# A change to a kernel

A Trainium2 kernel in raw Bass. Each change is traced through the code before it is run; then its result is given, and at the end why.

## The inputs

The reference program's inputs, by name, type and shape:

~~~text
x: float32 [4, 512, 1024]
ctx_4096: float32 [4, 64, 1024]
mask_BxS2_ik0: int32 [4, 64]
L0_xattn_lora_B: float32 [8, 1024, 64]
L0_xattn_router_W: float32 [8, 1024]
L0_xattn_router_b: float32 [8]
L1_xattn_Wq: float32 [1024, 1024]
L1_xattn_bq: float32 [1024]
L1_xattn_Wk: float32 [1024, 1024]
L1_xattn_bk: float32 [1024]
L1_xattn_Wv: float32 [1024, 1024]
L1_xattn_bv: float32 [1024]
L1_xattn_Wo: float32 [1024, 1024]
L1_xattn_bo: float32 [1024]
L1_xattn_ln_g: float32 [1024]
L1_xattn_ln_b: float32 [1024]
~~~

## The kernel

This version passes the check below. Parts that the changes do not touch are left out, as marked.

~~~python
from contextlib import ExitStack
import concourse.bass as bass
from concourse import mybir
F32 = mybir.dt.float32
F32R = mybir.dt.float32r
I32 = mybir.dt.int32
U8 = mybir.dt.uint8
ALU = mybir.AluOpType
ACT = mybir.ActivationFunctionType
AX_X = mybir.AxisListType.X
P = 128
NB = 4
TOK = 512
TT = TOK // P
H = 1024
HALF = H // 2
KC = H // P
NH = 32
HD = H // NH
HPC = P // HD
V = 64
# ... lines 22 to 28 stand in the diff
LORA_SCALE = 32.0 / R
FAR = 3.0e38
# ... lines 31 to 33 left out
CTX_PARTS = (slice(0, 1), slice(1, 2), slice(2, 4), slice(4, 8))
U = 256
TU = U // P
UNITS = NB * TOK // U
CHUNKS = UNITS * KC
TILES = NB * TOK // P
GROUPS = 2 * TILES
# ... lines 41 to 47 stand in the diff
AT_B = AT_ACT + 32768
AT_X = AT_B + 32768
AT_U = AT_X + 16384
AT_U_SB = AT_U + 16384
AT_SIGN = AT_U_SB + 4096
AT_FINITE = AT_SIGN + 8192
AT_H_T = AT_FINITE + 1024
AT_HN = AT_H_T + 6144
# ... lines 56 to 62 stand in the diff
       + [("V", k) for k in range(KC)] + [("Q", k) for k in Q_FIRST])
PLACE = {what: n for n, what in enumerate(SEQ)}
# ... lines 65 to 67 left out
def slot_of(what, k):
    return k if what == "Q" or (what == "V" and k < 2) else 5 + k % 3
def leave(i, g, part):
    return [("exit_high", i, g, part), ("exit_low", i, g, part)]
# ... lines 72 to 77 stand in the diff
    out += [("half", 0, 0), ("context_in", 0), ("half", 0, 1), ("keys", 0)]
    for n in range(1, HALVED):
# ... lines 80 to 99 stand in the diff
        for n, k in enumerate(Q_FIRST if i == 0 else range(KC)):
            out += [("query", i, 0, k)] + beside[i].get(n, [])
            if i == NB - 1 and n == 1:
                return out
        out += leave(i, 0, 0) + leave(i, 0, 1)
# ... lines 105 to 116 stand in the diff
        out += [("query", i, 1, KC - 1)] + leave(i, 1, 0) + [held]
        if late:
# ... lines 119 to 122 left out
def second_phase():
    last = NB - 1
    left = {s: [("query", last, 0, s + 2)] for s in range(6)}
    left[0] += [("flush", last, KC - 1)]
    left[4] += [("exit_high", last, 0, 0)]
    left[5] += [("exit_low", last, 0, 0)] + leave(last, 0, 1)
# ... lines 129 to 135 left out
def run(stages):
    for what, *index in first_phase() + [("zero",)] + second_phase():
        if what in stages:
            stages[what](*index)
# ... lines 140 to 144 left out
def wait(eng, sem, value):
    if value > 0:
        eng.wait_ge(sem, value)
# ... lines 148 to 150 left out
def xattn_kernel(nc, xT, ctxT, mask, BT, rW, rb, WqT, WkT, WvT, biases, WoT, ln_g, ln_b, out):
    x_v = xT.rearrange("b (k p) t -> b k p t", p=P)
# ... lines 153 to 157 left out
    k_d = nc.dram_tensor("keys", (2, NB, P, KC, V), F32, kind="Internal").ap()
    v_d = nc.dram_tensor("values", (2, NB * V, H), F32, kind="Internal").ap()
# ... lines 160 to 162 left out
    v_heads = v_d.rearrange("l (b v) (c g s d) -> l b g s v c d", v=V, g=2, s=2, d=HD)
    out_v = out.rearrange("b (t p) n -> (b t) p n", p=P)
    with ExitStack() as ctx:
        def sb(name, shape, dt=F32):
            return ctx.enter_context(nc.sbuf_tensor(name, shape, dt))
        def at(name, shape, offset, dt=F32):
            return nc.alloc_sbuf_tensor_at(name, shape, dt, offset=offset)
        def sem(name):
            return ctx.enter_context(nc.semaphore(name))
        ident = sb("ident", [P, P])
        bias_c = sb("bias_c", [P, 4, KC])
        bq_c, bk_c, bv_c, bo_c = (bias_c[:, k, :] for k in range(4))
        rw_c = sb("rw_c", [P, KC, NR])
        eps_c = sb("eps_c", [P, 1])
        mask_f = sb("mask_f", [P, NB, V])
# ... lines 178 to 189 stand in the diff
        stats = sb("stats", [P, 2, 6])
        last_stats = sb("last_stats", [P, 4, 6])
        mv = sb("mv", [P, 2])
        log_var = sb("log_var", [P, 1])
        guess = sb("guess", [P, 1])
        nudge = sb("nudge", [P, 1])
        rstd = sb("rstd", [P, 1])
        offset = sb("offset", [P, 1])
        assert nc.sbuf_base <= BASE
        w_hi = at("w_hi", [P, KC, H], AT_W_HI, F32R)
        w_lo = at("w_lo", [P, KC, H], AT_W_LO, F32R)
        act_hi = at("act_hi", [P, KC, TOK], AT_ACT, F32R)
        act_lo = at("act_lo", [P, KC, TOK], AT_ACT + 16384, F32R)
        b_hi = at("b_hi", [P, RC, H], AT_B, F32R)
        b_lo = at("b_lo", [P, RC, H], AT_B + 16384, F32R)
# ... lines 205 to 226 stand in the diff
        vbd = at("vbd", [P, KC, 2, P], AT_B + 16384, F32R)
        cx_raw = [at(f"cx_raw{k}", [P, 2, U], AT_B + 24576 + 2048 * k) for k in range(2)]
# ... lines 229 to 232 left out
        s_sb = [at(f"s_sb{k}", [P, TU * HPC, V], AT_U + 2048 * k) for k in range(4)]
        p_hi = [at(f"p_hi{k}", [P, 2, U], AT_U + 8192 + 2048 * k, F32R) for k in range(2)]
        p_lo = [at(f"p_lo{k}", [P, 2, U], AT_U + 12288 + 2048 * k, F32R) for k in range(2)]
        qb = [at(f"qb{k}", [P, 2, U], AT_U_SB + 2048 * k, F32R) for k in range(4)]
        wo_at = [(AT_STAGE, AT_STAGE + 4096), (AT_SIGN + 4096, AT_FINITE)] + [
# ... lines 238 to 242 left out
        lb_b = at("lb_b", [P, H], AT_QS + 4096)
        ps = ctx.enter_context(nc.psum_tensor("ps", [P, 8, 512], F32))
# ... lines 245 to 258 stand in the diff
        half_in = [[sem(f"half_in{n}{half}") for half in range(2)] for n in range(HALVED)]
        half_hi, half_lo = sem("half_hi"), sem("half_lo")
        stage_hi, stage_lo = sem("stage_hi"), sem("stage_lo")
        ctxhi_done, ctxlo_done, a_step, mask_step = sem("ctxhi_done"), sem("ctxlo_done"), sem("a_step"), sem("mask_step")
        k_mm, k_bank, k_copied, v_mm = sem("k_mm"), sem("k_bank"), sem("k_copied"), sem("v_mm")
# ... lines 264 to 271 stand in the diff
        h_shifted, hn_copied = sem("h_shifted"), sem("hn_copied")
        hn_stored = [sem(f"hn_stored{k}") for k in range(2)]
# ... lines 274 to 293 left out
        gain_done, out_ready = sem("gain_done"), sem("out_ready")
        last_gain, last_out = sem("last_gain"), sem("last_out")
# ... lines 296 to 301 stand in the diff
        def tile_at(s, c_tile, shift):
            return 2 * (s // KC - shift) + c_tile
        block = ctx.enter_context(nc.Block())
        @block.sync
        def _(sp):
# ... lines 307 to 313 left out
                    load_weight(BEHIND[n])
            def load_half(n, half):
# ... lines 316 to 322 stand in the diff
            load_context(0)
            load_half(0, 1)
# ... lines 325 to 331 left out
            sp.dma_start(rw_c[:], rW).then_inc(rw_in, 16)
            for c in range(KC):
                load_x(0, c)
            load_weight(5)
# ... lines 336 to 341 stand in the diff
                    load_behind(n)
            def split(n):
                load_behind(n)
            def key_parts(b):
                sp.wait_ge(klo_done, b + 1)
                for l, part in enumerate((k_hi[b][:], k_lo[:, b, :, :])):
                    sp.dma_start(k_d[l, b], part.bitcast(F32)).then_inc(k_stored, 16)
            def values_out():
# ... lines 350 to 355 left out
            def rows(i, c):
# ... lines 357 to 366 left out
            def flush(i, c):
# ... lines 368 to 381 left out
            def output_weight_in():
# ... lines 383 to 399 left out
            def load_keys(b, half, cs):
                for l in range(2):
                    for j in range(HPC if b or l == 0 else 0):
                        rows = slice(HD * j, HD * j + HD)
                        sp.dma_start(kbd[l][rows, j, cs, :].bitcast(F32), k_d[l, b, rows, cs, :]).then_inc(k_in[half], 16)
            def load_values(b, half):
                cs = slice(4 * half, 4 * half + 4)
# ... lines 407 to 412 left out
            def load_q(n):
                u, c = n // KC, n % KC
                a = KC * (u // 2) + c
                wait(sp, s_mm, n - 3)
                sp.wait_ge(q_stored[a % 4], 16 * (a // 4 + 1))
                sp.dma_start(qb[n % 4][:].bitcast(F32), q_d[u // 2, c, :, :, U * (u % 2):U * (u % 2) + U]).then_inc(q_in[n % 4], 16)
            def zero():
# ... lines 420 to 426 stand in the diff
                load_keys(0, 0, slice(0, KC))
# ... lines 428 to 430 left out
            def load_res(n):
                wait(sp, out_stored[n % 4], 16 * (n // 4))
                sp.dma_start(z_sb[n % 4][:], h_tiles[n]).then_inc(res_in[n % 4], 16)
            def store_out(n):
# ... lines 435 to 437 left out
                else:
                    for half in range(2):
                        cols = slice(half * HALF, (half + 1) * HALF)
                        sp.wait_ge(last_out, half + 1)
                        sp.dma_start(out_v[n, :, cols], z_sb[n % 4][:, cols]).then_inc(out_stored[n % 4], 16)
            def step(s):
# ... lines 444 to 489 left out
        def _(pe):
            def three(dst, pairs, first=True, last=True):
                n = len(pairs)
                for j, (lh, ll, rh, rl) in enumerate(pairs):
                    pe.matmul(dst, lh, rh, start=(first and j == 0), stop=False)
                    pe.matmul(dst, lh, rl, start=False, stop=False)
                    mm = pe.matmul(dst, ll, rh, start=False, stop=(last and j == n - 1))
                return mm
# ... lines 498 to 500 left out
            def keys(k):
# ... lines 502 to 508 left out
                for side in range(2):
# ... lines 510 to 517 left out
                    elif side == 0:
                        pe.wait_ge(stage_lo, PLACE["K", k] + 1)
                    for c in chunks:
# ... lines 521 to 524 left out
                        mm = pe.matmul(ps_k[c], weight(w_lo, c), ctx_hi[:, k, :], start=False, stop=closes)
                        if closes:
                            mm.then_inc(k_bank, 1)
                if k < KC - 1:
                    mm.then_inc(k_mm, 1)
            def values(k):
                slot = slot_of("V", k)
                pe.wait_ge(stage_lo, PLACE["V", k] + 1)
                for g in range(4):
                    t, cols = g // 2, slice(g % 2 * HALF, (g % 2 + 1) * HALF)
                    if k == 0:
                        pe.wait_ge(k_copied, 2 * g + 2)
                    rows = slice(t * P, (t + 1) * P)
# ... lines 538 to 573 stand in the diff
                    first, last = k == Q_FIRST[0], k == Q_FIRST[-1]
                else:
                    first, last = k == 0, k == KC - 1
                if g == 0:
                    pe.wait_ge(hlo_done, KC * i + k + 1)
                for _, j in exits(i, g, 0) + exits(i, g, 1) if last else enumerate(range(4)):
                    if first:
# ... lines 581 to 584 left out
                    cols = slice((4 * g + j) * P, (4 * g + j + 1) * P)
                    mm = three(ps_q[j], [(w_hi[:, k, cols], w_lo[:, k, cols], act_hi[:, k, :], act_lo[:, k, :])],
                               first=first, last=last)
                    if last:
                        mm.then_inc(q_mm, 1)
                if not last:
                    mm.then_inc(block_mm, 1)
            def pair(n, k):
                for j in range(2):
# ... lines 594 to 596 left out
                    cols = slice(c * P, (c + 1) * P)
                    mm = three(ps_q[2 + j], [(w_hi[:, k, cols], w_lo[:, k, cols], act_hi[:, k, :], act_lo[:, k, :])],
                               first=(k == 0), last=(k == KC - 1))
# ... lines 600 to 603 left out
            def scores(n):
# ... lines 605 to 613 left out
                for t in range(TU):
                    rows = slice(t * P, (t + 1) * P)
                    mm = three(ps_s[c % 2][:, t * HPC * V:(t + 1) * HPC * V].rearrange("p (h v) -> p h v", v=V),
                               [(qb[n % 4][:, 0, rows], qb[n % 4][:, 1, rows], kbd[0][:, :, c, :], kbd[1][:, :, c, :])])
                mm.then_inc(s_mm, 1)
            def p_transposed(n):
# ... lines 620 to 622 left out
                for g in range(2):
                    for t in range(TU):
                        mm = pe.transpose(ps_t[c % 2][:, g, t * P:(t + 1) * P],
# ... lines 626 to 628 left out
            def context(n):
# ... lines 630 to 635 left out
                for g in range(2):
                    pe.matmul(ps_v[c % 2][:, g, :], vbd[:, c, g, :], p_hi[c % 2][:, g, :], start=True, stop=False)
                    mm = pe.matmul(ps_v[c % 2][:, g, :], vbd[:, c, g, :], p_lo[c % 2][:, g, :], start=False, stop=True)
                mm.then_inc(pv_mm, 1)
            def projection(o, part):
# ... lines 641 to 645 left out
                rows, cols = slice(t * P, (t + 1) * P), slice(half * HALF, (half + 1) * HALF)
                for k in range(4 * part, 4 * part + 4):
# ... lines 648 to 651 left out
                    mm = three(ps_o[half], [(cx_hi[u][:, k, rows], cx_lo[u][:, k, rows], wo_hi[k][:, cols], wo_lo[k][:, cols])],
                               first=(k == 0), last=(k == KC - 1))
                if part == 1:
                    mm.then_inc(o_mm, 1)
            def last_projection(quarter):
                u, rows, cols = (UNITS - 1) % 2, slice((TU - 1) * P, TU * P), slice(HALF + quarter * U, HALF + quarter * U + U)
# ... lines 658 to 661 left out
                three((ps_o[1], ps_s[0])[quarter][:, 0:U], [(cx_hi[u][:, k, rows], cx_lo[u][:, k, rows], wo_hi[k][:, cols], wo_lo[k][:, cols])
                                                            for k in range(KC)]).then_inc(o_mm, 1)
            def step(s):
# ... lines 665 to 671 left out
                elif live(o, GROUPS):
# ... lines 673 to 679 stand in the diff
            dve.memset(act_hi[:, 0, :].bitcast(F32), 0.0).then_inc(warm_set, 1)
            def context_in(part):
                ks = CTX_PARTS[part]
                dve.wait_ge(ctxhi_done, part + 1)
                dve.tensor_tensor(ctx_lo[:, ks, :], ctx_t[:, ks, :], ctx_hi[:, ks, :], ALU.subtract).then_inc(ctxlo_done, 1)
            def adapter():
# ... lines 686 to 695 stand in the diff
                dve.wait_ge((half_hi, stage_hi)[side], n + 1)
                dve.tensor_tensor(w_lo[:, s, cols], stage[n][:, cols], w_hi[:, s, cols], ALU.subtract).then_inc((half_lo, stage_lo)[side], 1)
            def split(n):
                dve.wait_ge(stage_hi, n + 1)
                dve.tensor_tensor(split_part({"B": b_lo, "W": w_lo}, n), stage[LANDS[n]][:],
                                  split_part({"B": b_hi, "W": w_hi}, n), ALU.subtract).then_inc(stage_lo, 1)
            def key_parts(b):
                dve.wait_ge(khi_done, b + 1)
                dve.tensor_tensor(k_lo[:, b, :, :], k_full[:, b, :, :], k_hi[b][:], ALU.subtract).then_inc(klo_done, 1)
            def values_out():
                for g in range(4):
                    dve.wait_ge(vhi_done, g + 1)
                    dve.tensor_tensor(kv_sb[g][:, 1, :], ps_q[g], kv_sb[g][:, 0, :], ALU.subtract).then_inc(vlo_done, 1)
            def mask_addend():
                flat = mask_f[:].rearrange("p b v -> p (b v)")
                dve.wait_ge(mask_in, 16)
                dve.tensor_scalar(flat, mask_i[:], 0.0, None, ALU.not_equal).then_inc(mask_step, 1)
                dve.wait_ge(mask_step, 1)
                dve.tensor_reduce(n_set[:], mask_f[:], AX_X, ALU.add).then_inc(mask_step, 1)
                dve.wait_ge(mask_step, 2)
                dve.reciprocal(n_inv[:], n_set[:]).then_inc(mask_step, 1)
                dve.tensor_scalar(flat, mask_i[:], 0.0, FAR, ALU.is_equal, ALU.mult).then_inc(mask_step, 1)
                dve.wait_ge(mask_step, 4)
# ... lines 719 to 749 stand in the diff
            def rows(i, c):
# ... lines 751 to 753 left out
                wait(dve, hn_stored[j % 2], 16 * P // B * (j // 2))
                dve.transpose(hn_sb[j % 2][:, :, m % 2, :], h_t[m % 3][:].rearrange("p (t n) -> p t n", n=B)).then_inc(hn_copied, 1)
            def update(i, c):
                m = KC * i + c
                t_c = x_sb[:, c, :]
                if c:
                    h_low(m - 1)
                dve.wait_ge(up_mm, m + 1)
                dve.scalar_tensor_tensor(t_c, ps_up[c % 2], LORA_SCALE, t_c, ALU.mult, ALU.add).then_inc(t_ready, 1)
                wait(dve, edge_ready, m - 1)
                wait(dve, h_ready, m - 1)
                dve.wait_ge(t_ready, m + 1)
                dve.tensor_scalar(finite[m % 2][:], t_c, 0.0, 0.0, ALU.mult, ALU.is_equal).then_inc(f_ready, 1)
                dve.tensor_scalar(bound[m % 2][:], t_c, EDGE, -EDGE, ALU.min, ALU.max).then_inc(bound_ready, 1)
            def select(i, c):
                m = KC * i + c
                dve.wait_ge(bound_ready, m + 1)
                wait(dve, hn_copied, m - 2)
# ... lines 772 to 776 left out
            def last_low(i):
                h_low(KC * i + KC - 1)
            def flush(i, c):
# ... lines 780 to 854 left out
            def step(s):
# ... lines 856 to 869 left out
                for at_c, n in ((2, tile_at(s, 0, 2)), (6, tile_at(s, 1, 2))):
# ... lines 871 to 877 stand in the diff
            dve.wait_ge(gain_in, 32)
            dve.wait_ge(ag_done, TILES)
            for cols in halves:
                dve.scalar_tensor_tensor(z_sb[3][:, cols], z_sb[3][:, cols], mv[:, 0:1], g_b[:, cols],
                                         ALU.subtract, ALU.mult).then_inc(last_gain, 1)
            dve.wait_ge(last_gain, 2)
            dve.wait_ge(rstd_done, TILES)
            for cols in halves:
                dve.scalar_tensor_tensor(z_sb[3][:, cols], z_sb[3][:, cols], rstd[:, 0:1], lb_b[:, cols],
                                         ALU.mult, ALU.add).then_inc(last_out, 1)
        @block.scalar
        def _(act):
            act.preload_act_table_set("natural_log_exp_and_others")
            def context_in(part):
                ks = CTX_PARTS[part]
                act.wait_ge(ctx_in[part], 16)
                act.activation(ctx_hi[:, ks, :], ctx_t[:, ks, :], ACT.Copy).then_inc(ctxhi_done, 1)
            def half(n, side):
                cols = slice(side * HALF, (side + 1) * HALF)
                act.wait_ge(half_in[n][side], 16)
                wait(act, k_mm, n - 2)
                act.activation(w_hi[:, slot_of("K", n), cols], stage[n][:, cols], ACT.Copy).then_inc((half_hi, stage_hi)[side], 1)
            def split(n):
                what, k = SEQ[n]
                act.wait_ge(stage_in[LANDS[n]], 16 * LANDED[n])
                if what == "K":
                    wait(act, k_mm, k - 2)
                if what == "V" and k in (2, 3):
                    act.wait_ge(k_mm, k + 4)
                if what == "V" and k == 4:
                    act.wait_ge(k_bank, 4)
                if what == "V" and k >= 5:
                    act.wait_ge(v_mm, k - 2)
                if what == "Q" and k < 2:
                    act.wait_ge(v_mm, k + 1)
                if what == "Q" and k in (2, 3):
                    for j in (2 * k - 4, 2 * k - 3):
                        act.wait_ge(v_stored[j], 32)
                if what == "Q" and k >= 4:
                    act.wait_ge(v_mm, KC)
                act.activation(split_part({"B": b_hi, "W": w_hi}, n), stage[LANDS[n]][:], ACT.Copy).then_inc(stage_hi, 1)
            def keys_out():
                act.wait_ge(small_in, 16)
                act.wait_ge(stage_lo, PLACE["B", RC - 1] + 1)
                for c in range(KC):
                    act.wait_ge(k_bank, c // 2 + 1)
                    act.activation(k_full[:, :, c, :], ps_k[c].rearrange("p (b v) -> p b v", v=V), ACT.Identity,
                                   bias=bk_c[:, c:c + 1]).then_inc(k_copied, 1)
# ... lines 926 to 947 stand in the diff
            def flush(i, c):
                if c == KC - 2:
                    add_bias(KC * i + KC - 1)
            def select(i, c):
# ... lines 952 to 954 left out
                if m == KC - 2:
                    values_out()
# ... lines 957 to 961 left out
                act.activation(act_hi[:, c, :], h_t[m % 3][:], ACT.Copy).then_inc(hhi_done, 1)
            def q_high(n, bank, place):
                c = n % KC
                act.wait_ge(q_mm, place + 1)
                wait(act, q_stored[n % 4], 16 * (n // 4))
# ... lines 967 to 979 left out
            def zero():
                act.wait_ge(k_stored, 32 * NB)
                act.wait_ge(zeroed, 2)
                for j in range(HPC):
                    rows = slice(HD * j, HD * j + HD)
# ... lines 985 to 1011 left out
            def inverse_deviation(n):
# ... lines 1013 to 1015 left out
                wait(act, rstd_done, n)
                act.activation(guess[:], log_var[:], ACT.Exp, scale=-0.5).then_inc(guess_done, 1)
# ... lines 1018 to 1023 left out
            def step(s):
# ... lines 1025 to 1033 left out
                for at_c, stage_, n in ((2, inverse_deviation, tile_at(s, 0, 2)), (4, normalise, tile_at(s, 0, 2)),
                                        (6, inverse_deviation, tile_at(s, 1, 2)), (0, normalise, tile_at(s, 1, 3))):
# ... lines 1036 to 1057 stand in the diff
                    pool.memset(z[:].bitcast(F32), 0.0).then_inc(zeroed, 1)
            def normalise_p(n):
                c = n % KC
                pool.wait_ge(inv_done, n + 1)
                pool.tensor_tensor(s_sb[c % 4][:], s_sb[c % 4][:],
                                   s_inv[c % 2][:].unsqueeze(2).to_broadcast([P, TU * HPC, V]), ALU.mult).then_inc(p_ready, 1)
            def subtract_min(n):
# ... lines 1065 to 1067 left out
                pool.tensor_tensor(rest, rest, s_min[c % 2][:, ACT_HEADS:].unsqueeze(2).to_broadcast(
                    [P, TU * HPC - ACT_HEADS, V]), ALU.subtract).then_inc(sub_done, 1)
            def newton(n):
                pool.wait_ge(guess_done, n + 1)
                pool.tensor_scalar(nudge[:], mv[:, 1:2], EPS, guess[:, 0:1], ALU.add, ALU.mult).then_inc(nudge_done, 1)
                pool.wait_ge(nudge_done, 3 * n + 1)
                pool.tensor_scalar(nudge[:], nudge[:], guess[:, 0:1], -0.5, ALU.mult, ALU.mult).then_inc(nudge_done, 1)
                pool.wait_ge(nudge_done, 3 * n + 2)
                pool.tensor_scalar(nudge[:], nudge[:], 1.5, None, ALU.add).then_inc(nudge_done, 1)
                pool.wait_ge(nudge_done, 3 * n + 3)
                wait(pool, norm_done, n)
                pool.tensor_tensor(rstd[:], nudge[:], guess[:], ALU.mult).then_inc(rstd_done, 1)
# ... lines 1080 to 1087 left out
            def gain(n, half):
                cols = slice(half * HALF, (half + 1) * HALF)
# ... lines 1090 to 1092 left out
                pool.tensor_tensor(z_sb[n % 4][:, cols], z_sb[n % 4][:, cols], g_b[:, cols], ALU.mult).then_inc(gain_done, 1)
            def shift(n, half):
                cols = slice(half * HALF, (half + 1) * HALF)
                pool.wait_ge(gain_done, 2 * n + half + 1)
                pool.tensor_tensor(z_sb[n % 4][:, cols], z_sb[n % 4][:, cols], lb_b[:, cols], ALU.add).then_inc(out_ready, 1)
            def step(s):
# ... lines 1099 to 1108 left out
                for at_c, stage_, n, half in (
# ... lines 1110 to 1113 left out
                    if c == at_c and live(n, TILES - 1):
# ... lines 1115 to 1121 stand in the diff
    import concourse.bacc as bacc
    from concourse.bass_utils import run_bass_kernel_spmd
# ... lines 1124 to 1126 left out
    def by_blocks(a):
        a = np.asarray(a)
        return a.reshape(*a.shape[:-1], P // B, KC, B).swapaxes(-3, -2).reshape(a.shape)
    def by_halves(a):
        return np.asarray(a).reshape(KC, 2, P // 2)[:, ::-1].reshape(H)
    arrays = {
        "xT": lay(by_blocks(x), 0, 2, 1),
        "ctxT": lay(by_blocks(ctx_4096).reshape(NB * V, H), 1, 0),
        "mask": lay(mask_BxS2_ik0),
        "BT": lay(by_blocks(np.asarray(L0_xattn_lora_B).swapaxes(1, 2))).reshape(NR * R, H),
        "rW": lay(by_blocks(L0_xattn_router_W).reshape(NR, KC, P), 2, 1, 0), "rb": lay(L0_xattn_router_b),
# ... lines 1138 to 1149 left out
~~~

## The check

Each version is built for the chip and then run in the instruction-level simulator with its race detector on. The run must end, and the outputs must be finite and agree with the reference within bounds. A version can fail by a data race, a semaphore race, a deadlock, NaN or inf, wrong values, a read of memory that it has not written, or a refusal by the build. The simulator fills memory that was never written with NaN and refuses most reads of bytes that still belong to an earlier tile. The race detector takes semaphore waits and drains, with what follows from them, as order. Queue order serves between TensorE's matmuls and transposes, except in the row-tile case below; on another engine it does not order a compute instruction's write after an earlier compute instruction's read, whatever the distance. It also counts as data races, when nothing orders them, two engines on one PSUM bank and 32-partition quadrant, reads included; two matmuls from different row tiles of one tiling mode into one bank and quadrant; and two Pool instructions in which different Q7 cores both read or both write the same 16 partitions, the cores being counted from each operand's start partition. A wait on an engine's compute instruction covers its earlier compute instructions. Most reads of SBUF or PSUM bytes last written under another tensor's name are refused, padding included.

## Change 1, to the kernel above

~~~diff
--- before.py
+++ after.py
@@ -22,7 +22,9 @@
 R = 64
 NR = 8
 RC = NR * R // P
-LOG = R + NR
+LOW = R - NR
+QUAD = slice(96, 128)
+ROUTER = R + LOW - QUAD.start
 B = 32
 BLOCKS = TOK // B
 SCALE = float(HD) ** -0.5
@@ -41,7 +43,7 @@
 STEPS = CHUNKS + 22
 ACT_HEADS = 4
 EXPS = ACT_HEADS + 1
-BASE = 6144
+BASE = 4608
 AT_W_HI = BASE
 AT_W_LO = AT_W_HI + 32768
 AT_ACT = AT_W_LO + 32768
@@ -56,7 +58,7 @@
 AT_QS = AT_HN + 8192
 AT_STAGE = AT_QS + 8192
 AT_A_RHS = AT_STAGE + 16384
-AT_WO_SB = AT_A_RHS + 2304
+AT_WO_SB = AT_A_RHS + 4096
 Q_FIRST = (0, 1, 5, 4, 6, 7, 2, 3)
 HALVED = 4
 SEQ = ([("K", k) for k in range(KC)] + [("B", k) for k in range(RC)]
@@ -72,6 +74,8 @@
 def first_phase():
     def split(what, *ks):
         return [("split", PLACE[what, k]) for k in ks]
+    def tokens(i, *ks):
+        return [("tokens", i, k) for k in ks]
     def up(i, c, between=(), ahead=()):
         return ([("rows", i, c - 2)] if c >= 2 else []) + [*ahead, ("update", i, c), *between, ("select", i, c)]
     out = []
@@ -80,20 +84,23 @@
         out += [("context_in", n)] if n < HALVED - 1 else []
         out += [("half", n, 0), ("half", n, 1), ("keys", n)]
     out += [("context_in", HALVED - 1)]
-    out += split("K", 4) + [("adapter",), ("keys", 4)] + split("K", 5, 6, 7) + split("B", 0, 1)
-    out += [("route", 0), ("keys", 5)] + split("B", 2, 3) + [("keys", 6), ("expand", 0, 0)] + split("V", 0)
-    out += [("keys", 7), ("keys_out",), ("expand", 0, 1)] + split("V", 1) + [("values", 0)] + split("V", 2) + [("mask_in",)]
+    out += split("K", 4) + [("adapter",), ("keys", 4)] + tokens(0, *range(KC)) + split("K", 5, 6)
+    out += [("route", 0), ("keys", 5)] + split("K", 7) + split("B", 0, 1) + [("keys", 6)] + split("B", 2, 3)
+    out += [("keys", 7), ("keys_out",), ("expand", 0)] + split("V", 0, 1) + [("values", 0)] + split("V", 2)
     for c in range(KC - 1):
         out += up(0, c, split("V", c + 3) if c + 3 < KC else split("Q", c + 3 - KC)) + [("values", c + 1)]
     out += [("values_out",)] + up(0, 7, split("Q", 5, 4))
-    beside = {0: {1: [("last_low", 0)] + split("Q", 6, 7) + [("flush", 0, 6), ("key_parts", 0)], 2: [("flush", 0, 7), ("key_parts", 1)],
-                  3: split("Q", 2) + [("mask",), ("key_parts", 2)], 4: split("Q", 3) + [("key_parts", 3)], 5: [("route", 1)]}}
+    beside = {0: {0: [("mask_in",)],
+                  1: [("last_low", 0)] + split("Q", 6, 7) + [("flush", 0, 6), ("key_parts", 0)], 2: [("flush", 0, 7), ("key_parts", 1)],
+                  3: split("Q", 2) + [("mask",), ("key_parts", 2)], 4: split("Q", 3) + tokens(1, 0, 1, 2),
+                  5: [("key_parts", 3)] + tokens(1, 3, 4, 5), 6: tokens(1, 6, 7) + [("route", 1)]}}
     for i in range(1, NB):
         beside[i] = {n: [("last_low", i)] * (n == 1) + [("flush", i, 5 + n)] * (n in (1, 2)) for n in range(KC)}
         if i < NB - 1:
-            beside[i][3] += [("route", i + 1)]
-            beside[i][5] += [("expand", i + 1, 0)]
-            beside[i][6] += [("expand", i + 1, 1)]
+            beside[i][1] += tokens(i + 1, 0, 1, 2)
+            beside[i][2] += tokens(i + 1, 3, 4, 5)
+            beside[i][3] += tokens(i + 1, 6, 7) + [("route", i + 1)]
+            beside[i][5] += [("expand", i + 1)]
             for n in range(KC - 1):
                 beside[i][n] += [("output_weight", KC * (i - 1) + n)]
     for i in range(NB):
@@ -105,12 +112,10 @@
         if 0 < i < NB - 1:
             out += [("output_weight", KC * i - 1)]
         late = 1 if i == 0 else 0
-        if i == 0:
-            out += [("expand", 1, 0)]
         for k in range(KC - 1):
             out += [("query", i, 1, k)]
             if k == 0 and i == 0:
-                out += [("expand", 1, 1), ("output_weight_in",)]
+                out += [("expand", 1), ("output_weight_in",)]
             if k >= late:
                 out += up(i + 1, k - late)
         held = out.pop()
@@ -178,12 +183,10 @@
         n_set = sb("n_set", [P, NB])
         n_inv = sb("n_inv", [P, NB])
         rb_b = sb("rb_b", [P, NR])
-        a_sb = sb("a_sb", [P, TT, R])
-        lg = sb("lg", [P, TT, NR])
-        lg_max = sb("lg_max", [P, TT])
-        lg_sum = sb("lg_sum", [P, TT])
-        lg_inv = sb("lg_inv", [P, TT])
-        w_sb = sb("w_sb", [P, TT, NR])
+        lg_max = sb("lg_max", [P, BLOCKS])
+        lg_sum = sb("lg_sum", [P, BLOCKS])
+        lg_inv = sb("lg_inv", [P, BLOCKS])
+        choose = sb("choose", [P, P], F32R)
         s_min = [sb(f"s_min{k}", [P, TU * HPC]) for k in range(2)]
         s_sum = [sb(f"s_sum{k}", [P, TU * HPC]) for k in range(2)]
         s_inv = [sb(f"s_inv{k}", [P, TU * HPC]) for k in range(2)]
@@ -205,22 +208,32 @@
         x_sb = at("x_sb", [P, KC, TOK], AT_X)
         u_hi = at("u_hi", [P, RC, TOK], AT_U, F32R)
         u_lo = at("u_lo", [P, RC, TOK], AT_U + 8192, F32R)
-        u_sb = [at(f"u_sb{k}", [P, NR, R], AT_U_SB + 2048 * k) for k in range(2)]
+        u_f = [at(f"u_f{k}", [P, TOK], AT_U_SB + 2048 * k) for k in range(2)]
+        x_hi = [at(f"x_hi{k}", [P, TOK], AT_U + 4096 * k, F32R) for k in range(3)]
+        x_lo = [at(f"x_lo{k}", [P, TOK], AT_U + 4096 * k + 2048, F32R) for k in range(3)]
+        w_rows = at("w_rows", [P, TOK], AT_U + 12288, F32R)
+        a_t = at("a_t", [P, TOK], AT_U + 14336)
+        lg = at("lg", [P, BLOCKS, NR], AT_U)
+        w_split = at("w_split", [P, BLOCKS, RC, 4], AT_U + 2048, F32R)
+        lg_blocks = at("lg_blocks", [P, BLOCKS, B], AT_U_SB)
+        w_blocks = at("w_blocks", [P, BLOCKS, B], AT_U_SB + 2048)
+        w_turned = at("w_turned", [P, TOK], AT_U_SB)
         bound = [at(f"bound{k}", [P, TOK], AT_SIGN + 2048 * k) for k in range(2)]
         finite = [at(f"finite{k}", [P, TOK], AT_FINITE + 512 * k, U8) for k in range(2)]
         h_t = [at(f"h_t{k}", [P, TOK], AT_H_T + 2048 * k) for k in range(3)]
         hn_sb = [at(f"hn_sb{k}", [P, BLOCKS, 2, B], AT_HN + 4096 * k) for k in range(2)]
         q_sb = [at(f"q_sb{k}", [P, 2, TOK], AT_QS + 4096 * k if k < 2 else AT_STAGE + 4096 * k, F32R) for k in range(4)]
         stage = [at(f"stage{k}", [P, H], AT_STAGE + 4096 * k if k < 4 else AT_QS + 4096 * (k - 4)) for k in range(6)]
-        a_rhs = at("a_rhs", [P, KC, LOG], AT_A_RHS)
+        a_w = [at("a_w0", [P, KC, P], AT_A_RHS, F32R), at("a_w1", [P, KC, P], AT_SIGN + 4096, F32R)]
+        a_sum = at("a_sum", [P, KC, R], AT_U_SB)
         ctx_t = at("ctx_t", [P, KC, NB * V], AT_U)
         ctx_hi = at("ctx_hi", [P, KC, NB * V], AT_W_HI + 3 * 4096, F32R)
         ctx_lo = at("ctx_lo", [P, KC, NB * V], AT_W_LO + 3 * 4096, F32R)
         kv_sb = [at(f"kv_sb{k}", [P, 2, HALF], (AT_W_HI, AT_W_LO)[k % 2] + (2 + k // 2) * 4096, F32R) for k in range(4)]
         k_full = at("k_full", [P, NB, KC, V], AT_QS)
         k_lo = at("k_lo", [P, NB, KC, V], AT_QS, F32R)
-        k_hi = [at(f"k_hi{k}", [P, KC, V], (AT_WO_SB if k < 2 else AT_SIGN + 4096) + 2048 * (k % 2), F32R) for k in range(NB)]
-        mask_i = at("mask_i", [P, NB * V], AT_SIGN + 6144, I32)
+        k_hi = [at(f"k_hi{k}", [P, KC, V], AT_WO_SB + 2048 * (k % 2), F32R) for k in range(NB)]
+        mask_i = at("mask_i", [P, NB * V], AT_U_SB, I32)
         wo_raw = [at(f"wo_raw{k}", [P, HALF], AT_STAGE + 2048 * k) for k in range(2)]
         wo_sb = [at(f"wo_sb{k}", [P, 2, HALF], (AT_STAGE + 4096, AT_WO_SB)[k], F32R) for k in range(2)]
         kbd = [at(f"kbd{n}", [P, HPC, KC, V], AT_B + 8192 * k, F32R) for k, n in enumerate(("_hi", "_lo"))]
@@ -245,14 +258,15 @@
         ps_q = [ps[:, k, :] for k in range(4)]
         ps_k = [ps[:, c // 2, c % 2 * U:(c % 2 + 1) * U] for c in range(KC)]
         ps_up = [ps[:, 4, :], ps[:, 5, :]]
-        ps_u = [ps[:, 7, :], ps[:, 6, :]]
-        ps_al = ps[:, 7, 0:TT * LOG].rearrange("p (t n) -> p t n", t=TT)
+        ps_u = [ps[:, k, :] for k in (6, 7, 4, 5)]
+        ps_a = ps[:, 7, :]
         ps_v = [ps[:, k, :].rearrange("p (g n) -> p g n", g=2) for k in range(2)]
         ps_o = [ps[:, 2, :], ps[:, 3, :]]
         ps_s = [ps[:, 4, :], ps[:, 5, :]]
         ps_t = [ps[:, 6, :].rearrange("p (g n) -> p g n", g=2), ps[:, 7, :].rearrange("p (g n) -> p g n", g=2)]
         ident_set, ident_ready, warm_set = sem("ident_set"), sem("ident_ready"), sem("warm_set")
-        small_in, mask_in, x_in = sem("small_in"), sem("mask_in"), sem("x_in")
+        small_in, mask_in = sem("small_in"), sem("mask_in")
+        x_in = [sem(f"x_in{c}") for c in range(KC)]
         rw_in, rb_in = sem("rw_in"), sem("rb_in")
         ctx_in = [sem(f"ctx_in{k}") for k in range(len(CTX_PARTS))]
         stage_in = [sem(f"stage_in{k}") for k in range(6)]
@@ -264,8 +278,10 @@
         khi_done, klo_done, k_stored = sem("khi_done"), sem("klo_done"), sem("k_stored")
         vhi_done, vlo_done = sem("vhi_done"), sem("vlo_done")
         v_stored = [sem(f"v_stored{k}") for k in range(4)]
-        al_mm, route, route_exp = sem("al_mm"), sem("route"), sem("route_exp")
-        u_ready, ut_mm, uhi_done, ulo_done = sem("u_ready"), sem("ut_mm"), sem("uhi_done"), sem("ulo_done")
+        a_clear, choose_ready = sem("a_clear"), sem("choose_ready")
+        xhi_done, xlo_done, a_mm, a_copied = sem("xhi_done"), sem("xlo_done"), sem("a_mm"), sem("a_copied")
+        route, route_exp, w_ready, w_mm = sem("route"), sem("route_exp"), sem("w_ready"), sem("w_mm")
+        u_made, uhi_done, ulo_done = sem("u_made"), sem("uhi_done"), sem("ulo_done")
         up_mm, t_ready, f_ready = sem("up_mm"), sem("t_ready"), sem("f_ready")
         bound_ready, edge_ready, h_ready = sem("bound_ready"), sem("edge_ready"), sem("h_ready")
         hhi_done, hlo_done = sem("hhi_done"), sem("hlo_done")
@@ -296,6 +312,7 @@
         res_in = [sem(f"res_in{k}") for k in range(4)]
         out_stored = [sem(f"out_stored{k}") for k in range(4)]
         ALL = NB * KC
+        ROUTE = 16
         def split_part(both, n):
             what, k = SEQ[n]
             return both["B"][:, k, :] if what == "B" else both["W"][:, slot_of(what, k), :]
@@ -316,7 +333,7 @@
                 cols = slice(half * HALF, (half + 1) * HALF)
                 sp.dma_start(stage[n][:, cols], w_v["K"][n][:, cols]).then_inc(half_in[n][half], 16)
             def load_x(i, c):
-                sp.dma_start(x_sb[:, c, :], x_v[i, c]).then_inc(x_in, 16)
+                sp.dma_start(x_sb[:, c, :], x_v[i, c]).then_inc(x_in[c], 16)
             def load_context(part):
                 sp.dma_start(ctx_t[:, CTX_PARTS[part], :], ctx_v[:, CTX_PARTS[part], :]).then_inc(ctx_in[part], 16)
             load_half(0, 0)
@@ -336,6 +353,7 @@
             sp.dma_start(rb_b[:], rb.unsqueeze(0).to_broadcast([P, NR])).then_inc(rb_in, 16)
             sp.dma_start(bias_c[:], biases).then_inc(small_in, 16)
             def mask_load():
+                sp.wait_ge(ulo_done, RC)
                 sp.dma_start(mask_i[:], mask.rearrange("b v -> (b v)").unsqueeze(0).to_broadcast([P, NB * V])).then_inc(mask_in, 16)
             def half(n, side):
                 if side:
@@ -420,7 +438,7 @@
                 sp.wait_ge(k_stored, 32 * NB)
                 for k in range(4):
                     sp.wait_ge(v_stored[k], 32)
-                sp.wait_ge(ut_mm, TT * NB)
+                sp.wait_ge(ulo_done, RC * NB)
                 for n in range(2):
                     load_q(n)
                 sp.wait_ge(zeroed, 1)
@@ -538,36 +556,36 @@
                     mm = three(ps_q[g], [(ctx_hi[:, k, rows], ctx_lo[:, k, rows], w_hi[:, slot, cols], w_lo[:, slot, cols])],
                                first=(k == 0), last=(k == KC - 1))
                 mm.then_inc(v_mm, 1)
-            def a_and_logits(i):
+            def tokens(i, k):
+                x_h, x_l = x_hi[k % 3][:], x_lo[k % 3][:]
+                if k == 0:
+                    if i == 0:
+                        pe.wait_ge(a_step, 8)
+                    wait(pe, u_made, RC * i)
+                pe.wait_ge(xlo_done, KC * i + k + 1)
+                pe.matmul(ps_a, a_w[0][:, k, :], x_h, start=(k == 0), stop=False)
+                pe.matmul(ps_a, a_w[0][:, k, :], x_l, start=False, stop=False)
+                pe.matmul(ps_a, a_w[1][:, k, :], x_h, start=False, stop=(k == KC - 1)).then_inc(a_mm, 1)
+            def expand(i):
                 if i == 0:
-                    pe.wait_ge(a_step, 4)
-                    pe.wait_ge(ident_ready, 1)
-                pe.wait_ge(x_in, 16 * KC * (i + 1))
-                wait(pe, ulo_done, TT * i)
-                for t in range(TT):
-                    for k in range(KC):
-                        mm = pe.matmul(ps_al[:, t, :], x_sb[:, k, t * P:(t + 1) * P], a_rhs[:, k, :],
-                                       start=(k == 0), stop=(k == KC - 1))
-                mm.then_inc(al_mm, 1)
-            def expand(i, e):
-                for t in (2 * e, 2 * e + 1):
-                    pe.wait_ge(u_ready, TT * i + t + 1)
-                    if t >= 2:
-                        pe.wait_ge(ulo_done, TT * i + t - 1)
-                    for j in range(RC):
-                        mm = pe.transpose(ps_u[t % 2][:, j * P:(j + 1) * P],
-                                          u_sb[t % 2][:].rearrange("p n r -> p (n r)")[:, j * P:(j + 1) * P], ident[:])
-                    mm.then_inc(ut_mm, 1)
+                    pe.wait_ge(choose_ready, 2 * RC)
+                pe.wait_ge(w_ready, i + 1)
+                wait(pe, t_ready, KC * i)
+                for j in range(RC):
+                    rows = slice(B * j, B * j + 4)
+                    pe.matmul(ps_u[j], choose[rows, :], w_rows[rows, :], start=True, stop=True).then_inc(w_mm, 1)
             def update(i, c):
                 m = KC * i + c
                 if m == 0:
                     pe.wait_ge(stage_lo, PLACE["B", RC - 1] + 1)
-                if c == 0:
-                    pe.wait_ge(ulo_done, TT * (i + 1))
                 wait(pe, t_ready, m - 1)
                 cols = slice(c * P, (c + 1) * P)
-                three(ps_up[c % 2], [(b_hi[:, j, cols], b_lo[:, j, cols], u_hi[:, j, :], u_lo[:, j, :])
-                                     for j in range(RC)]).then_inc(up_mm, 1)
+                for j in range(RC):
+                    if c == 0:
+                        pe.wait_ge(ulo_done, RC * i + j + 1)
+                    mm = three(ps_up[c % 2], [(b_hi[:, j, cols], b_lo[:, j, cols], u_hi[:, j, :], u_lo[:, j, :])],
+                               first=(j == 0), last=(j == RC - 1))
+                mm.then_inc(up_mm, 1)
             def query(i, g, k):
                 if i == 0 and g == 0:
                     pe.wait_ge(stage_lo, PLACE["Q", k] + 1)
@@ -673,7 +691,7 @@
                     projection(o, part)
                 if live(s - 6, CHUNKS):
                     context(s - 6)
-            run({"keys": keys, "values": values, "route": a_and_logits, "expand": expand, "update": update,
+            run({"keys": keys, "values": values, "tokens": tokens, "expand": expand, "update": update,
                  "query": query, "pair": pair, "step": step})
         @block.vector
         def _(dve):
@@ -686,10 +704,17 @@
                 for n in range(3):
                     if n >= 1:
                         dve.wait_ge(a_step, n)
-                    dve.tensor_tensor(a_rhs[:, :, 0:R], ctx_t[:, :, 0:R] if n == 0 else a_rhs[:, :, 0:R],
+                    dve.tensor_tensor(a_sum[:], ctx_t[:, :, 0:R] if n == 0 else a_sum[:],
                                       ctx_t[:, :, (n + 1) * R:(n + 2) * R], ALU.add).then_inc(a_step, 1)
+                dve.wait_ge(a_step, 3)
+                dve.tensor_copy(a_w[0][:, :, 0:R], a_sum[:]).then_inc(a_step, 1)
                 dve.wait_ge(rw_in, 16)
-                dve.tensor_copy(a_rhs[:, :, R:LOG], rw_c[:]).then_inc(a_step, 1)
+                dve.tensor_copy(a_w[0][:, :, R + LOW:P], rw_c[:]).then_inc(a_step, 1)
+                dve.wait_ge(a_step, 5)
+                dve.wait_ge(a_clear, 1)
+                dve.tensor_tensor(a_w[0][:, :, R:R + LOW], a_sum[:, :, 0:LOW], a_w[0][:, :, 0:LOW], ALU.subtract).then_inc(a_step, 1)
+                dve.tensor_tensor(a_w[1][:, :, LOW:R], a_sum[:, :, LOW:R], a_w[0][:, :, LOW:R], ALU.subtract).then_inc(a_step, 1)
+                dve.tensor_tensor(a_w[1][:, :, R + LOW:P], rw_c[:], a_w[0][:, :, R + LOW:P], ALU.subtract).then_inc(a_step, 1)
             def half(n, side):
                 cols = slice(side * HALF, (side + 1) * HALF)
                 s = slot_of("K", n)
@@ -719,31 +744,55 @@
                 dve.tensor_scalar(n_set[:], n_inv[:], 0.0, None, ALU.mult).then_inc(mask_step, 1)
                 dve.wait_ge(mask_step, 5)
                 dve.tensor_tensor(mask_f[:], mask_f[:], n_set[:].unsqueeze(2).to_broadcast([P, NB, V]), ALU.add).then_inc(mask_step, 1)
+            def tokens(i, k):
+                if i == 0:
+                    dve.wait_ge(xhi_done, k + 1)
+                    dve.tensor_tensor(x_lo[k % 3][:], x_sb[:, k, :], x_hi[k % 3][:], ALU.subtract).then_inc(xlo_done, 1)
             def router(i):
-                done = 7 * i
-                bc = [P, TT, NR]
+                done = ROUTE * i
+                bc = [QUAD.stop - QUAD.start, BLOCKS, NR]
                 if i == 0:
                     dve.wait_ge(rb_in, 16)
-                dve.wait_ge(al_mm, i + 1)
-                wait(dve, u_ready, TT * i)
-                dve.tensor_tensor(lg[:], ps_al[:, :, R:LOG], rb_b[:].unsqueeze(1).to_broadcast(bc), ALU.add).then_inc(route, 1)
-                dve.tensor_copy(a_sb[:], ps_al[:, :, 0:R]).then_inc(route, 1)
-                dve.wait_ge(route, done + 2)
-                dve.tensor_reduce(lg_max[:], lg[:], AX_X, ALU.max).then_inc(route, 1)
+                    dve.wait_ge(a_clear, 2)
+                dve.wait_ge(a_copied, i + 1)
+                dve.transpose(lg_blocks[QUAD], a_t[QUAD].rearrange("p (t n) -> p t n", n=B)).then_inc(route, 1)
+                dve.tensor_tensor(a_t[0:LOW, :], a_t[0:LOW, :], a_t[R:R + LOW, :], ALU.add).then_inc(route, 1)
+                dve.wait_ge(route, done + 1)
+                dve.tensor_tensor(lg[QUAD], lg_blocks[QUAD, :, ROUTER:ROUTER + NR], rb_b[QUAD].unsqueeze(1).to_broadcast(bc),
+                                  ALU.add).then_inc(route, 1)
                 dve.wait_ge(route, done + 3)
-                dve.tensor_tensor(lg[:], lg[:], lg_max[:].unsqueeze(2).to_broadcast(bc), ALU.subtract).then_inc(route, 1)
+                dve.tensor_reduce(lg_max[QUAD], lg[QUAD], AX_X, ALU.max).then_inc(route, 1)
+                dve.wait_ge(route, done + 4)
+                dve.tensor_tensor(lg[QUAD], lg[QUAD], lg_max[QUAD].unsqueeze(2).to_broadcast(bc), ALU.subtract).then_inc(route, 1)
+                dve.tensor_copy(a_t[R:P, :], a_t[0:R, :]).then_inc(route, 1)
                 dve.wait_ge(route_exp, i + 1)
-                dve.tensor_reduce(lg_sum[:], lg[:], AX_X, ALU.add).then_inc(route, 1)
-                dve.wait_ge(route, done + 5)
-                dve.reciprocal(lg_inv[:], lg_sum[:]).then_inc(route, 1)
-                dve.wait_ge(route, done + 6)
-                dve.tensor_tensor(w_sb[:], lg[:], lg_inv[:].unsqueeze(2).to_broadcast(bc), ALU.mult).then_inc(route, 1)
-            def expand(i, e):
-                for t in (2 * e, 2 * e + 1):
-                    dve.wait_ge(uhi_done, TT * i + t + 1)
-                    cols = slice(t * P, (t + 1) * P)
-                    dve.tensor_tensor(u_lo[:, :, cols], ps_u[t % 2].rearrange("p (j n) -> p j n", j=RC),
-                                      u_hi[:, :, cols], ALU.subtract).then_inc(ulo_done, 1)
+                dve.tensor_reduce(lg_sum[QUAD], lg[QUAD], AX_X, ALU.add).then_inc(route, 1)
+                dve.wait_ge(route, done + 7)
+                dve.reciprocal(lg_inv[QUAD], lg_sum[QUAD]).then_inc(route, 1)
+                dve.wait_ge(route, done + 8)
+                dve.tensor_tensor(lg[QUAD], lg[QUAD], lg_inv[QUAD].unsqueeze(2).to_broadcast(bc), ALU.mult).then_inc(route, 1)
+                dve.wait_ge(route, done + 9)
+                weights = lg[QUAD].rearrange("p t (j s) -> p t j s", s=2)
+                dve.tensor_copy(w_split[QUAD, :, :, 0:2], weights).then_inc(route, 1)
+                dve.wait_ge(route, done + 10)
+                dve.tensor_tensor(w_split[QUAD, :, :, 2:4], weights, w_split[QUAD, :, :, 0:2], ALU.subtract).then_inc(route, 1)
+                dve.wait_ge(route, done + 11)
+                for j in range(RC):
+                    dve.tensor_copy(w_blocks[B * j:B * j + B, :, 0:4], w_split[QUAD, :, j, :]).then_inc(route, 1)
+                dve.wait_ge(route, done + 15)
+                dve.transpose(w_turned[:].rearrange("p (t n) -> p t n", n=B), w_blocks[:]).then_inc(route, 1)
+            def expand(i):
+                def low(j):
+                    dve.wait_ge(uhi_done, RC * i + j + 1)
+                    dve.tensor_tensor(u_lo[:, j, :], u_f[j % 2][:], u_hi[:, j, :], ALU.subtract).then_inc(ulo_done, 1)
+                for j in range(RC):
+                    if j >= 2:
+                        low(j - 2)
+                        dve.wait_ge(ulo_done, RC * i + j - 1)
+                    dve.wait_ge(w_mm, RC * i + (j + 1 if j < 2 else RC))
+                    dve.tensor_tensor(u_f[j % 2][:], ps_u[j], a_t[:], ALU.mult).then_inc(u_made, 1)
+                low(2)
+                low(3)
             def h_low(m):
                 dve.wait_ge(hhi_done, m + 1)
                 dve.tensor_tensor(act_lo[:, m % KC, :], h_t[m % 3][:], act_hi[:, m % KC, :], ALU.subtract).then_inc(hlo_done, 1)
@@ -871,7 +920,8 @@
                     if c == at_c and live(n, TILES):
                         moments(n)
             run({"context_in": context_in, "adapter": adapter, "half": half, "split": split, "key_parts": key_parts,
-                 "values_out": values_out, "mask": mask_addend, "route": router, "expand": expand, "rows": rows, "update": update,
+                 "values_out": values_out, "mask": mask_addend, "tokens": tokens, "route": router,
+                 "expand": expand, "rows": rows, "update": update,
                  "select": select, "last_low": last_low, "flush": flush, "exit_low": exit_low, "pair_out": pair_out,
                  "output_weight": output_weight, "step": step})
             halves = [slice(0, HALF), slice(HALF, H)]
@@ -926,22 +976,32 @@
             def key_parts(b):
                 if b == 0:
                     act.wait_ge(k_copied, KC)
-                if b == NB - 1:
-                    act.wait_ge(mask_step, 4)
+                if b >= 2:
+                    act.wait_ge(k_stored, 32 * b)
                 act.activation(k_hi[b][:], k_full[:, b, :, :], ACT.Copy).then_inc(khi_done, 1)
             def values_out():
                 act.wait_ge(v_mm, KC)
                 for g in range(4):
                     act.activation(kv_sb[g][:, 0, :], ps_q[g], ACT.Copy).then_inc(vhi_done, 1)
+            def tokens(i, k):
+                if i == 0 and k == 0:
+                    act.wait_ge(a_step, 3)
+                act.wait_ge(x_in[k], 16 * (i + 1))
+                wait(act, up_mm, KC * i)
+                if k >= 3:
+                    act.wait_ge(a_mm, KC * i + k - 2)
+                act.activation(x_hi[k % 3][:], x_sb[:, k, :], ACT.Copy).then_inc(xhi_done, 1)
             def router_exp(i):
-                act.wait_ge(route, 7 * i + 4)
-                act.activation(lg[:], lg[:], ACT.Exp).then_inc(route_exp, 1)
-            def expand(i, e):
-                wait(act, up_mm, KC * i)
-                for t in (2 * e, 2 * e + 1):
-                    act.wait_ge(ut_mm, TT * i + t + 1)
-                    act.activation(u_hi[:, :, t * P:(t + 1) * P], ps_u[t % 2].rearrange("p (j n) -> p j n", j=RC),
-                                   ACT.Copy).then_inc(uhi_done, 1)
+                act.wait_ge(a_mm, KC * (i + 1))
+                act.activation(a_t[:], ps_a, ACT.Copy).then_inc(a_copied, 1)
+                act.wait_ge(route, ROUTE * i + 5)
+                act.activation(lg[QUAD], lg[QUAD], ACT.Exp).then_inc(route_exp, 1)
+                act.wait_ge(route, ROUTE * (i + 1))
+                act.activation(w_rows[:], w_turned[:], ACT.Copy).then_inc(w_ready, 1)
+            def expand(i):
+                for j in range(RC):
+                    act.wait_ge(u_made, RC * i + j + 1)
+                    act.activation(u_hi[:, j, :], u_f[j % 2][:], ACT.Copy).then_inc(uhi_done, 1)
             def add_bias(m):
                 act.wait_ge(hlo_done, m + 1)
                 act.activation(h_t[m % 3][:], h_t[m % 3][:], ACT.Identity, bias=bo_c[:, m % KC:m % KC + 1]).then_inc(h_shifted, 1)
@@ -1036,22 +1096,28 @@
                     if c == at_c and live(n, TILES):
                         stage_(n)
             run({"context_in": context_in, "half": half, "split": split, "keys_out": keys_out, "key_parts": key_parts,
-                 "route": router_exp,
+                 "tokens": tokens, "route": router_exp,
                  "expand": expand, "select": select, "flush": flush, "exit_high": exit_high, "pair_out": pair_out,
                  "output_weight": output_weight, "zero": zero, "step": step})
         @block.gpsimd
         def _(pool):
             pool.memset(ident[:], 0.0).then_inc(ident_set, 1)
             pool.memset(eps_c[:], EPS).then_inc(ident_set, 1)
+            pool.memset(a_w[1][:].bitcast(F32), 0.0).then_inc(a_clear, 1)
+            pool.memset(w_blocks[:], 0.0).then_inc(a_clear, 1)
             pool.wait_ge(ident_set, 2)
             pool.affine_select(out=ident[:], in_=ident[:], compare_op=ALU.not_equal, fill=1.0, base=0,
                                pattern=[[-1, P]], channel_multiplier=1).then_inc(ident_ready, 1)
-            def expand(i, e):
-                for t in (2 * e, 2 * e + 1):
-                    pool.wait_ge(route, 7 * (i + 1))
-                    wait(pool, ut_mm, TT * i + t - 1)
-                    pool.tensor_tensor(u_sb[t % 2][:], a_sb[:, t, :].unsqueeze(1).to_broadcast([P, NR, R]),
-                                       w_sb[:, t, :].unsqueeze(2).to_broadcast([P, NR, R]), ALU.mult).then_inc(u_ready, 1)
+            pool.wait_ge(ident_ready, 1)
+            for j in range(RC):
+                for s in range(2):
+                    rows, high, low = slice(B * j, B * j + B), B * j + s, B * j + 2 + s
+                    pool.tensor_tensor(choose[rows, R * s:R * s + R], ident[rows, high:high + 1].to_broadcast([B, R]),
+                                       ident[rows, low:low + 1].to_broadcast([B, R]), ALU.add).then_inc(choose_ready, 1)
+            def tokens(i, k):
+                if i:
+                    pool.wait_ge(xhi_done, KC * i + k + 1)
+                    pool.tensor_tensor(x_lo[k % 3][:], x_sb[:, k, :], x_hi[k % 3][:], ALU.subtract).then_inc(xlo_done, 1)
             def zero():
                 pool.wait_ge(bound_ready, ALL)
                 for z in (kbd[0], kbd[1], vbd):
@@ -1115,7 +1181,7 @@
                         stage_(n, half)
                 if c != 6 and live(s - 7, CHUNKS):
                     ctx_low(s - 7)
-            run({"expand": expand, "zero": zero, "step": step})
+            run({"tokens": tokens, "zero": zero, "step": step})
 def kernel(x, ctx_4096, mask_BxS2_ik0, L0_xattn_lora_B, L0_xattn_router_W, L0_xattn_router_b, L1_xattn_Wq, L1_xattn_bq,
            L1_xattn_Wk, L1_xattn_bk, L1_xattn_Wv, L1_xattn_bv, L1_xattn_Wo, L1_xattn_bo, L1_xattn_ln_g, L1_xattn_ln_b):
     import numpy as np
~~~

### Trace

1. The diff, in order.
   - Constants: LOW=56, QUAD=96..127, ROUTER=24, BASE 4608, and the a_rhs area grows to 4096 bytes.
   - Order lists: new `tokens` entries, `expand` taken once per batch, `mask_in` moved.
   - SBUF: a_sb, lg and w_sb leave; choose joins. New fixed-address names are u_f, x_hi/x_lo, w_rows, a_t, lg, w_split, lg_blocks, w_blocks, w_turned, a_w and a_sum; k_hi and mask_i move.
   - PSUM: ps_u becomes banks 6, 7, 4, 5; ps_a is bank 7.
   - Semaphores: x_in per chunk; a_clear, choose_ready, xhi_done, xlo_done, a_mm, a_copied, w_ready, w_mm and u_made are new.
   - SP: the mask load and `zero` wait on ulo_done.
   - PE: tokens, expand, and update with a wait per j.
   - DVE: adapter, tokens, router, expand.
   - ACT: key_parts, tokens, router_exp, expand.
   - Pool: memsets, choose, tokens.

2. Space. The named buffers are 512+128+256+4+1024+16+16+32 = 1988 bytes, plus lg_max/lg_sum/lg_inv 192, choose 512, s_* 192, stats 48, last_stats 96, mv 8 and five singles 20. That is 3056, and about 3300 if each is rounded to 32. `assert nc.sbuf_base <= BASE` allows 4608. At the top, AT_ACT is 70144, AT_B 102912, AT_X 135680, AT_U 152064, AT_U_SB 168448, AT_SIGN 172544, AT_FINITE 180736, AT_QS 196096, AT_STAGE 204288, AT_A_RHS 220672 and AT_WO_SB 224768. The last area ends at 228864, below 224 KiB = 229376, so it fits.

3. Adapter. a_step goes 3 sums, 4 high copy, 5 router copy, then 6, 7, 8. a_w[0] columns 0:64, 64:120 and 120:128 are all written. a_w[1] is zeroed by Pool, and `dve.wait_ge(a_clear, 1)` precedes the writes into it. PE waits for 8. Nothing unwritten is read here.

4. Token products. Slot k%3 is reused after `act.wait_ge(a_mm, KC * i + k - 2)`: k=3 needs 1, k=7 needs 5. Bank 7 is reopened for batch i only after `wait(pe, u_made, RC * i)`, so all four ps_u reads are over. For i=1 ACT's `wait(act, up_mm, KC * i)` frees u_hi and u_lo. These close.

5. Router semaphore count. transpose 1, add 2, bias 3, max 4, subtract 5, copy 6, sum 7, reciprocal 8, mult 9, high copy 10, low 11, four copies 15, transpose 16. ROUTE=16 agrees. ACT's exp at 5 follows the subtract.

6. Router operands, one at a time. lg, rb_b, lg_max and lg_inv all start at 96. The second instruction is `dve.tensor_tensor(a_t[0:LOW, :], a_t[0:LOW, :], a_t[R:R + LOW, :], ALU.add)`. a_t lies in SBUF (`at("a_t", [P, TOK], AT_U + 14336)`). The first input covers partitions 0 to 55 and starts at 0; the second covers 64 to 119 and starts at 64. Is this legal on VectorE? The Trainium skill (VectorE: DVE Perf Modes) states that the compiler back end compares the start partitions of the SBUF inputs of a `tensor_tensor` and refuses the instruction with NCC_IBIR297 when they differ. The exception it gives concerns PSUM pointer scalars of other instructions. No printed line moves either input. The same page calls such an instruction a possible hang with a later one, so it is unsafe beyond the refusal. `tensor_copy(a_t[R:P, :], a_t[0:R, :])` has one input and is not touched by the rule.

7. w_blocks. It spans AT_U_SB+2048, 2048 bytes, zeroed once by `pool.memset(w_blocks[:], 0.0)`. u_f[1] lies on exactly those bytes. In route 0 the copies fill columns 0:4 of each block and the transpose reads all 32; columns 4:32 hold the memset. Then expand(0) writes u_f[1] for j=1 and j=3. In route 1 only columns 0:4 are rewritten, and `dve.transpose(w_turned[:]..., w_blocks[:])` again reads columns 4:32, last written as u_f[1]. No second memset is printed: Pool runs only tokens, zero and step. The values would be harmless, since `choose[rows]` takes four rows per quadrant, but the read falls under the rule on another tensor's bytes. This is a second fault, met at run time in route 1.

8. Other aliases. lg and w_split (1024 bytes) lie over x_hi[0] and x_lo[0], read last before a_mm reaches 8(i+1). lg_blocks is written in QUAD and read in QUAD. w_turned is written whole. u_lo[2] covers w_rows: low(2) follows `dve.wait_ge(w_mm, ... RC)`. u_lo[3] covers a_t: low(3) waits on uhi_done, which follows u_made of j=3, the last read of a_t. Every one of these is ordered.

9. Banks in expand and update. ps_u[2] is bank 4, and so is ps_up[0]. PE's update(i, 0) starts its j=0 product after `pe.wait_ge(ulo_done, RC * i + 1)`. On DVE, trip j=2 runs low(0) first, which raises ulo_done to RC*i+1, and only then reads ps_u[2] into u_f[0]. Does anything else hold PE back? For i=0, values(0) waits on a stage_lo increment from the V split, which follows expand(0) on DVE, so it is ordered. For i=1 the order is expand(1), query(0,1,1), update(1,0). query with k=1, g=1 takes neither the hlo_done wait nor the `first` branch. `t_ready` at 7 belongs to batch 0. PE may therefore write bank 4 at ulo_done 5 with DVE's read of bank 4 still to come. This is an unordered overwrite as well as a bank conflict, a third fault. For i≥2 the deciding waits of query(…,1,0), lines 581 to 584, are left out.

10. expand on PE. Row tiles 0, 32, 64 and 96 write four different banks, so no two row tiles share one. `wait(pe, t_ready, KC * i)` frees banks 4 and 5 from the previous batch. Pool's choose reads ident after `pool.wait_ge(ident_ready, 1)`.

11. Mask and keys. mask_i moves to AT_U_SB; its load waits ulo_done 4, when u_f is finished with for batch 0. key_parts 2 and 3 reuse the k_hi slots after k_stored 64 and 96, the full totals of stores 0 to b-1. The k_d stores themselves wait on klo_done. These hold.

12. Ranking. Three faults stand: the cross-quadrant add in step 6, found when the instruction is compiled; the stale padding read in step 7, at route 1; and the bank 4 race in step 9, at update(1,0). The build comes before any run and its refusal depends on no schedule. The forecast is a refusal by the build, with the stale-byte read next if the build lets the add through.

Verdict before the run: the build refuses it (chance of passing: 6 in 100).

### Result

The version read memory that it had not written, or went out of bounds.

~~~text
RuntimeError: Attempt to read data for sbuf tensor w_blocks_71 (id: 54) accessed memory that's potentially conflicting with
  - u_f1_59 (line 174, 
~~~

## Trying a fix

Step 7 found this fault: `w_blocks` (id 54) is the tensor read by the transpose in route 1, and `u_f1` is the other name on its bytes. Its definition is given line 174; the list is cut there. Writing all 32 columns in every route cures it without space or a new count. Step 9's bank 4 race needs `u_made`.

~~~diff
--- before.py
+++ after.py
@@ -581,4 +581,6 @@
                 wait(pe, t_ready, m - 1)
                 cols = slice(c * P, (c + 1) * P)
+                if c == 0:
+                    pe.wait_ge(u_made, RC * i + 3)
                 for j in range(RC):
                     if c == 0:
@@ -779,5 +781,6 @@
                 dve.wait_ge(route, done + 11)
                 for j in range(RC):
-                    dve.tensor_copy(w_blocks[B * j:B * j + B, :, 0:4], w_split[QUAD, :, j, :]).then_inc(route, 1)
+                    dve.tensor_copy(w_blocks[B * j:B * j + B, :, :].rearrange("p t (r s) -> p t r s", s=4),
+                                    w_split[QUAD, :, j, :].unsqueeze(2).to_broadcast([B, BLOCKS, B // 4, 4])).then_inc(route, 1)
                 dve.wait_ge(route, done + 15)
                 dve.transpose(w_turned[:].rearrange("p (t n) -> p t n", n=B), w_blocks[:]).then_inc(route, 1)
~~~

The four copies now write every byte that the transpose reads, under its own name; rows beyond the first four of each quadrant hold repeats that `choose` never takes. ROUTE stays 16 and space is unchanged. The wait for the third `u_made` needs only the earlier expand products, so it adds no cycle. The run got past the add of step 6. Risks are the four-dimensional broadcast and races behind left-out lines. Chance of passing: 77 in 100.

The patched version passed the check.

The patched version passed and was not run on a chip. The broadcast copies end the foreign read, on which no result depended; `pool.memset(w_blocks[:], 0.0)` and its wait are now unneeded. The `u_made` wait closes bank 4's race by the code, unproven alone, and gives up an early j=0 product. Line 174 is not the definition of `u_f1` but the return line inside `at`, which every fixed-address tensor shares. The wait for the third `u_made` needs more than the expand products: `low(0)` and ACT's first `uhi_done` of the batch come before it too.

## Why change 1 failed

The rule comes from the check: most reads of SBUF or PSUM bytes last written under another tensor's name are refused, padding included. Before the change there was no `w_blocks`: Pool wrote each `u_sb` tile whole, and the routing weights lay in `w_sb`, a buffer of their own.

On a chip the stale values would do no damage (not run). They are transposed into rows 4 to 31 of each quadrant, and `expand` multiplies only `w_rows[rows, :]` with `slice(B * j, B * j + 4)`. Only the checker objects to this read.

The trace in hindsight. Step 7 had the cause exactly. Step 6 made the forecast wrong: it took the page's NCC_IBIR297 refusal as certain for this check's build. The failing version reached route 1 in the simulator, after route 0's `dve.tensor_tensor(a_t[0:LOW, :], a_t[0:LOW, :], a_t[R:R + LOW, :], ALU.add)`, and the patched version passes with that line. The build did not give the refusal that the page names. Nothing printed shows that this build applies that check.

Step 6's hang also closes by the page's model. The bias add's first input starts in quadrant 3, the add's in quadrant 0, so the bias add is held.

Step 9's bank 4 race follows from the code, but the failing run stopped before it and no run reported it. In the patched version `pe.wait_ge(u_made, RC * i + 3)` puts the read of bank 4 before `update(i, 0)`. Bank 5 needs nothing more: its read comes before `low(3)`, whose `ulo_done` is awaited before `update(i, 1)`.

To carry over. Where a tile is cleared once, shares its bytes with a tile written each batch, and is later only partly rewritten before a whole-tile read, trace the second batch and ask who last wrote the padding. A compiler refusal named by a skill page should not outrank such a certain fault unless the check is known to apply it.
